# A change to a kernel

A Trainium2 kernel in raw Bass. Each change is traced through the code before it is run; then its result is given, and at the end why.

## The inputs

From the reference program:

~~~python
kernel_name = 'mk_adaln_d1_jaxref_r8_a32c88'
~~~

The reference program's inputs, by name, type and shape:

~~~text
L0_attn_hidden_states: float32 [4, 512, 512]
L0_attn_Wq: float32 [4096, 512]
L0_attn_Wkr: float32 [512, 512]
L0_attn_Wdk: float32 [512, 512]
L0_attn_Wupk: float32 [512, 512]
L0_attn_Wupv: float32 [1024, 512]
L0_attn_Wo: float32 [512, 4096]
L0_ffn_router_weight: float32 [64, 512]
L0_ffn_router_bias: float32 [64]
L0_ffn_expert_bias: float32 [64, 512]
L0_c: float32 [4, 512]
L0_wmod: float32 [512, 3072]
~~~

## The kernel

This version passes the check below. Parts that the changes do not touch are left out, as marked.

~~~python
from contextlib import ExitStack
import numpy as np
import concourse.bass as bass
from concourse import mybir
F32 = mybir.dt.float32
F32R = mybir.dt.float32r
ALU = mybir.AluOpType
ACT = mybir.ActivationFunctionType
P = 128
BATCH, SEQ, HID = 4, 512, 512
HEADS, KV, HD = 32, 8, 128
GROUP = HEADS // KV
LOW = 64
ROPE_HALF = 32
EXPERTS = 64
CH = HID // P
QT = SEQ // P
TILES = BATCH * QT
STEPS = BATCH * GROUP
NOPE = HD - 2 * ROPE_HALF
KVC = NOPE + HD
CAUSAL = P * QT * (QT + 1) // 2
SCALE = 1.0 / float(np.sqrt(np.float32(HD)))
EPS = 1e-5
MASKED = -1e30
LOWEST = -3e38
CHUNKS = ["wo0", "wo1", "wo2", "wo3", "wk", "wq0", "wv", "wq1", "wq2", "wq3"]
CHUNK_STEP = {1: [0, 1], 2: [2], 3: [3], 10: [4, 5], 11: [6], 12: [7], 13: [8], 14: [9]}
HALVES = [(3, 2), (1, 0)]
FIRST_CHUNKS = CHUNKS[4:]
def q_offset(qt):
    return P * qt * (qt + 1) // 2
KEY_ORDER = [0, 1, 3, 2]
KEY_OFFSET = {0: 0, 1: 512, 3: 896, 2: 1024}
class Mark:
    def __init__(self, ctx, nc, name, per=1, stride=STEPS, start=0):
        self.sem, self.per, self.stride, self.start = ctx.enter_context(nc.semaphore(name)), per, stride, start
    def up(self, instruction):
        instruction.then_inc(self.sem, 1)
    def wait(self, engine, t, n=None):
        g, k = t
        n = self.per if n is None else n
        constant = self.start + self.per * k + n
        if isinstance(g, int):
            value = self.per * self.stride * g + constant
            if value > 0:
                engine.wait_ge(self.sem, value)
        else:
            assert constant > 0
            engine.wait_ge(self.sem, g * (self.per * self.stride) + constant)
class Count:
    def __init__(self, ctx, nc, name):
        self.sem, self.value = ctx.enter_context(nc.semaphore(name)), 0
    def up(self, instruction, by=1):
        instruction.then_inc(self.sem, by)
        self.value += by
        return self.value
    def wait(self, engine, value=None):
        engine.wait_ge(self.sem, self.value if value is None else value)
def build(nc, A, out):
    pe, act, dve, pool, sp = nc.tensor, nc.scalar, nc.vector, nc.gpsimd, nc.sync
    ctx = ExitStack()
    with ctx:
        def mark(name, per=1, stride=STEPS, start=0):
            return Mark(ctx, nc, name, per, stride, start)
        def count(name):
            return Count(ctx, nc, name)
        base = (nc.sbuf_base + 63) // 64 * 64
        class Region:
            def __init__(self, start):
                self.at = start
            def take(self, name, shape, dt=F32):
                t = nc.alloc_sbuf_tensor_at(name, shape, dt, offset=self.at)
                self.at += (4 * int(np.prod(shape[1:])) + 31) // 32 * 32
                return t
        whole = Region(base)
        ident = whole.take("ident", [P, P])
# ... lines 78 to 82 left out
        stage = [whole.take(f"stage{i}", [P, HID]) for i in range(2)]
        attention_only = whole.at
# ... lines 85 to 90 left out
        OT = [whole.take(f"OT_{p}", [P, GROUP, SEQ], F32R) for p in ("hi", "lo")]
        PT = [whole.take(f"PT_{p}", [P, CAUSAL], F32R) for p in ("hi", "lo")]
# ... lines 93 to 96 left out
        kv_raw = whole.take("kv_raw", [P, SEQ])
        wait_slot = whole.take("wait_slot", [P, QT])
        rot_c = whole.take("rot_c", [P, SEQ])
        rot_s = whole.take("rot_s", [P, SEQ])
        row_max, neg_max, row_sum, row_inv = (
            [whole.take(f"{n}{i}", [P, QT]) for i in range(2)] for n in ("row_max", "neg_max", "row_sum", "row_inv"))
        assert whole.at <= nc.sbuf_usable_end
        pro = Region(shared)
# ... lines 105 to 122 left out
        bank = {n: ctx.enter_context(nc.psum_tensor(f"bank_{n}", [P, 512], F32))
                for n in ("ta", "tb", "s3", "s2", "s1", "q", "pv", "x")}
        wc_d = nc.dram_tensor("wc_scratch", [KV, P, CH, KVC], F32).ap()
        mod_d = nc.dram_tensor("mod_scratch", [4, BATCH, HID], F32).ap()
# ... lines 127 to 135 left out
        dve_pro, dve_mod, dve_ln, dve_xn, dve_h = (count("dve_pro"), count("dve_mod"), count("dve_ln"),
                                                   count("dve_xn"), count("dve_h"))
# ... lines 138 to 140 left out
        def load_wmod(j):
            if j >= 2:
                pe_mod.wait(sp, j - 1)
            d_wmod[j % 2].up(sp.dma_start(wmod[j % 2][:], wmod_v[j]), 16)
        def load_wup(n):
            if n >= 2:
                pe_comb.wait(act, CH * (n - 1))
            d_wup[n % 2].up(act.dma_start(wup[n % 2][:], A["wup"][n]), 16)
# ... lines 149 to 160 left out
        n = dve_pro.up(dve.tensor_scalar(c_exp[:], c_exp[:], 1.0, None, ALU.add))
        dve_pro.wait(dve, n)
        n = dve_pro.up(dve.reciprocal(c_exp[:], c_exp[:]))
        dve_pro.wait(dve, n)
        silu_ready = dve_pro.up(dve.tensor_tensor(c_silu[:], c_in[:], c_exp[:], ALU.mult))
        dve_pro.up(dve.memset(power[:], -0.5))
# ... lines 167 to 281 left out
        pool_w = mark("pool_w", 1, len(CHUNKS))
        d_w = [ctx.enter_context(nc.semaphore(f"d_w{i}")) for i in range(2)]
        parts = [2 if c == "wk" else 1 for c in CHUNKS]
        FIRST = len(FIRST_CHUNKS)
        def chunk_event(i):
            return FIRST + i
# ... lines 288 to 292 left out
        def first_dma_value(i):
            return 16 * sum(parts[4 + j] for j in range(i % 2, i + 1, 2))
# ... lines 295 to 330 left out
        pe_qp = mark("pe_qp")
# ... lines 332 to 346 left out
        dve_s = mark("dve_s", 2)
        dve_nm = mark("dve_nm", 2)
        dve_ri = mark("dve_ri", 2)
        dve_r = mark("dve_r")
# ... lines 351 to 353 left out
        dve_y = mark("dve_y", QT, BATCH, start=1)
# ... lines 355 to 358 left out
        def passes(hi_lo_a, hi_lo_b):
            return [(hi_lo_a[0], hi_lo_b[1]), (hi_lo_a[1], hi_lo_b[0]), (hi_lo_a[0], hi_lo_b[0])]
        def unit_of(t):
            return t[0], t[1] // GROUP
        def before(t, n=1):
            return t[0], t[1] - n
        def q_proj(t):
            g, k = t
            b, h = (k // GROUP) % BATCH, k % GROUP
            dve_r.wait(pe, before(t))
            if b == 0:
                i = CHUNKS.index(f"wq{h}")
                shift = 0 if k < STEPS else 1
                pool_w.wait(pe, (g, len(CHUNKS) * (shift - 1) + chunk_event(i)), 1)
            for c in range(CH):
                for n, (w, x) in enumerate(passes(wq, hT)):
                    mm = pe.matmul(bank["q"][:], w[:, h, c, :], x[:, b * CH + c, :],
                                   start=(c == 0 and n == 0), stop=(c == CH - 1 and n == 2))
            pe_qp.up(mm)
        def q_rope(t, k_first=False):
            pe_qp.wait(dve, t)
            pool_q.wait(dve, before(t))
            if t[1] % GROUP == 1 or k_first:
                pool_ka.wait(dve, unit_of(t))
            dve.tensor_tensor(rot_c[:], bank["q"][:], cos_t[:], ALU.mult)
            dve.tensor_tensor(rot_s[0:64, :], bank["q"][64:128, :], sin_t[64:128, :], ALU.mult)
            dve_r.up(dve.tensor_tensor(rot_s[64:128, :], bank["q"][0:64, :], sin_t[0:64, :], ALU.mult))
            dve_r.wait(pool, t)
            pool_a.up(pool.tensor_tensor(rot_c[:], rot_c[:], rot_s[:], ALU.add))
# ... lines 388 to 404 left out
        def k_proj(u):
            dve_y.wait(pe, before(u, 2))
            pe_k.up(project(u, wk, "wk"))
        def v_proj(u):
            act_kn.wait(pe, u)
            pe_v.up(project(u, wv, "wv"))
# ... lines 411 to 415 left out
        def k_rope(u, last_q):
            ps = bank["x"]
            pe_k.wait(dve, u)
            pool_a.wait(dve, last_q)
            dve.tensor_tensor(kv_raw[:], ps[:], cos_t[:], ALU.mult)
            dve.tensor_tensor(rot_s[0:32, :], ps[64:96, :], sin_t[64:96, :], ALU.mult)
            dve_kr.up(dve.tensor_tensor(rot_s[64:96, :], ps[0:32, :], sin_t[0:32, :], ALU.mult))
            dve_kr.wait(pool, u)
            pool_ka.up(pool.tensor_tensor(kv_raw[:], kv_raw[:], rot_s[:], ALU.add))
        def k_nope(u):
            pool_ka.wait(act, u)
            act.activation(kv_raw[32:64, :], bank["x"][32:64, :], ACT.Copy)
            act_kn.up(act.activation(kv_raw[96:128, :], bank["x"][96:128, :], ACT.Copy))
# ... lines 429 to 434 left out
        def v_transpose(u):
            act_vraw.wait(pe, u)
            for j in range(QT):
                mm = pe.transpose(bank["x"][:, j * P:(j + 1) * P], kv_raw[:, j * P:(j + 1) * P], ident[:])
            pe_vt.up(mm)
        v_flat = [w[:].rearrange("p j d -> p (j d)") for w in v]
        def v_split_hi(u):
            pe_vt.wait(act, u)
            pe_pv.wait(act, (u[0], GROUP * u[1] - 1))
            act_v.up(act.activation(v_flat[0], bank["x"][:], ACT.Copy))
        def v_split_lo(u):
            act_v.wait(dve, u)
            dve_v.up(dve.tensor_tensor(v_flat[1], bank["x"][:], v_flat[0].bitcast(F32), ALU.subtract))
        score_bank = {3: bank["s3"][:, 0:512], 2: bank["s2"][:, 0:384], 1: bank["s1"][:, 0:256],
                      0: bank["s1"][:, 256:384]}
        QUERY_ORDER = [3, 2, 1, 0]
        def scores(t):
            pool_q.wait(pe, t)
            if t[1] % GROUP == 0:
                pool_k.wait(pe, unit_of(t))
            dve_s.wait(pe, before(t))
            for qt in QUERY_ORDER:
                for n, (q, k) in enumerate(passes(qT[t[1] % 2], kT)):
                    mm = pe.matmul(score_bank[qt], q[:, qt * P:(qt + 1) * P], k[:, 0:(qt + 1) * P],
                                   start=(n == 0), stop=(n == 2))
                pe_s.up(mm)
        def row(t, qt):
            return probs[t[1] % 2][:, q_offset(qt):q_offset(qt + 1)]
        def mask_and_max(t, half):
# ... lines 464 to 473 left out
            dve_nm.up(dve.tensor_scalar(neg_max[m][:, cols], row_max[m][:, cols], -SCALE, None, ALU.mult))
        def exponentials(t, half):
            m = t[1] % 2
            dve_nm.wait(act, t, half + 1)
            for qt in HALVES[half]:
                ins = act.activation(row(t, qt), row(t, qt), ACT.Exp, bias=neg_max[m][:, qt:qt + 1], scale=SCALE,
                                     accum_out=row_sum[m][:, qt:qt + 1])
            act_exp.up(ins)
        def invert_sums(t, half):
            m = t[1] % 2
            cols = slice(HALVES[half][1], HALVES[half][0] + 1)
            act_exp.wait(dve, t, half + 1)
            dve_ri.up(dve.reciprocal(row_inv[m][:, cols], row_sum[m][:, cols]))
        def normalise(t, half):
            dve_ri.wait(act, t, half + 1)
            for qt in HALVES[half]:
                ins = act.activation(row(t, qt), row(t, qt), ACT.Copy, scale=row_inv[t[1] % 2][:, qt:qt + 1])
            if half:
                act_norm.up(ins)
        T_PARTS = [("ta", [0]), ("tb", [1, 3]), ("ta", [2])]
        def transpose_part(t, n):
            name, keys = T_PARTS[n]
            start = KEY_OFFSET[keys[0]]
            if n == 0:
                act_norm.wait(pe, t)
                dve_t.wait(pe, before(t))
            if n == 2:
                dve_t.wait(pe, t, 1)
            for kb in keys:
                for qt in range(kb, QT):
                    o = KEY_OFFSET[kb] - start + (qt - kb) * P
                    mm = pe.transpose(bank[name][:, o:o + P], row(t, qt)[:, kb * P:(kb + 1) * P], ident[:])
            pe_t.up(mm)
# ... lines 507 to 510 left out
        def split_part(t, n):
            at, size = part_range(n)
            pe_t.wait(act, t, n + 1)
            act_t.up(act.activation(PT[0][:, at:at + size], bank[T_PARTS[n][0]][:, 0:size], ACT.Copy))
            act_t.wait(dve, t, n + 1)
            dve_t.up(dve.tensor_tensor(PT[1][:, at:at + size], bank[T_PARTS[n][0]][:, 0:size],
                                       PT[0][:, at:at + size].bitcast(F32), ALU.subtract))
        def values(t, first_unit=False):
            h = t[1] % GROUP
            dve_t.wait(pe, t)
            if h == 0:
                dve_v.wait(pe, unit_of(t))
                dve_y.wait(pe, before(unit_of(t)), 3)
            else:
                dve_o.wait(pe, before(t))
            for kb in KEY_ORDER:
                for n, (a, p) in enumerate(passes(v, PT)):
                    mm = pe.matmul(bank["pv"][:, kb * P:SEQ], a[:, kb, :],
                                   p[:, KEY_OFFSET[kb]:KEY_OFFSET[kb] + (QT - kb) * P],
                                   start=(kb == 0 and n == 0), stop=(kb == KEY_ORDER[-1] and n == 2))
            pe_pv.up(mm)
        def o_split_hi(t):
            pe_pv.wait(act, t)
            act_o.up(act.activation(OT[0][:, t[1] % GROUP, :], bank["pv"][:], ACT.Copy))
        def o_split_lo(t):
            h = t[1] % GROUP
            act_o.wait(dve, t)
            dve_o.up(dve.tensor_tensor(OT[1][:, h, :], bank["pv"][:], OT[0][:, h, :].bitcast(F32), ALU.subtract))
        def out_proj(u, last=False):
            dve_o.wait(pe, (u[0], GROUP * u[1] + GROUP - 1))
            if u[1] == 0:
                pool_w.wait(pe, (u[0], chunk_event(3)), 1)
            for j in range(QT):
                ps = bank["pv" if j % 2 == 0 else "x"]
                if j == 1 and not last:
                    dve_v.wait(pe, (u[0], u[1] + 1))
                if j >= 2:
                    dve_y.wait(pe, u, j - 1)
                for h in range(GROUP):
                    for n, (o, w) in enumerate(passes(OT, wo)):
                        mm = pe.matmul(ps[:], o[:, h, j * P:(j + 1) * P], w[:, h, :],
                                       start=(h == 0 and n == 0), stop=(h == GROUP - 1 and n == 2))
                pe_op.up(mm)
        def add_out(u):
            for j in range(QT):
                ps = bank["pv" if j % 2 == 0 else "x"]
                i = (u[1] % BATCH) * QT + j
                pe_op.wait(dve, u, j + 1)
                dve_y.up(dve.tensor_tensor(y[:, i, :], ps[:], y[:, i, :], ALU.add))
        def step(g, k, last=False, first=False):
            t, u = (g, k), (g, k // GROUP)
            h = k % GROUP
            has1, has3 = not last or k + 1 < STEPS, not last or k + 3 < STEPS
            more = not last or u[1] + 1 < BATCH
            nxt1, nxt3, prev, un = (g, k + 1), (g, k + 3), (g, k - 1), (g, u[1] + 1)
            nxt2 = (g, k + 2)
            has2 = not last or k + 2 < STEPS
            transpose_part(t, 0)
            transpose_part(t, 1)
            if has1:
                scores(nxt1)
            transpose_part(t, 2)
            if has3:
                q_proj(nxt3)
            if h == 0 and not first:
                out_proj(before(u))
            if more and h == 1:
                k_proj(un)
            if more and h == 2:
                v_proj(un)
            if more and h == 3:
                v_transpose(un)
            values(t)
            split_part(t, 0)
            split_part(t, 1)
            if not first:
                o_split_hi(prev)
            if h == 0:
                v_split_hi(u)
            if more and h == 2:
                k_nope(un)
            if more and h == 3:
                v_raw(un)
            if has2 and not first:
                q_split(nxt2)
            if more and h == 2:
                k_split(un)
            split_chunks(g, k, last)
            if has1:
                mask_and_max(nxt1, 0)
                exponentials(nxt1, 0)
                mask_and_max(nxt1, 1)
            split_part(t, 2)
            if not first:
                o_split_lo(prev)
            if h == 0:
                v_split_lo(u)
            if has1:
                exponentials(nxt1, 1)
                for half in (0, 1):
                    invert_sums(nxt1, half)
                    normalise(nxt1, half)
            if has3:
                q_rope(nxt3)
            if more and h == 1:
                k_rope(un, nxt3)
            if h == 0 and not first:
                add_out(before(u))
        def split_chunks(g, k, last):
            for i in CHUNK_STEP.get(k, []):
                name = CHUNKS[i]
                if last and i >= 4:
                    continue
                def free(name=name):
                    if name[:2] == "wo":
                        pe_pv.wait(act, (g, 0))
                    elif name == "wv":
                        pe_v.wait(act, (g, BATCH - 1))
                    elif name == "wk":
                        pe_k.wait(act, (g, BATCH - 1))
                    else:
                        pe_qp.wait(act, (g, STEPS - GROUP + int(name[2])))
                chunk_split(name, i % 2, dma_value(g, i), (g, chunk_event(i)), free)
        def group_loads(g, last=False):
            for i, name in enumerate(CHUNKS):
                if last and i >= 4:
                    break
                def stage_free(i=i):
                    pool_w.wait(sp, (g, chunk_event(i) - 2), 1)
                chunk_load(g if i < 4 else g + 1, name, i % 2, stage_free)
        ready = [layer_norm(0)]
# ... lines 642 to 655 left out
        for w in d_wc:
            w.wait(sp)
        for i, name in enumerate(FIRST_CHUNKS):
            def stage_free(i=i):
                if i >= 2:
                    pool_w.wait(sp, (0, i - 2), 1)
            chunk_load(0, name, i % 2, stage_free)
            chunk_split(name, i % 2, first_dma_value(i), (0, i), lambda: None)
# ... lines 664 to 671 left out
        dve_pro.wait(dve, rot_clear)
        d_const.wait(dve)
        dve_y.wait(dve, (0, -1))
        zero = (0, 0)
        k_proj(zero)
# ... lines 677 to 686 left out
        for half in (0, 1):
            mask_and_max(zero, half)
            exponentials(zero, half)
        for half in (0, 1):
# ... lines 691 to 702 left out
        for k in range(1, STEPS):
            step(KV - 1, k, last=True)
        final = (KV - 1, STEPS - 1)
        o_split_hi(final)
        o_split_lo(final)
        out_proj((KV - 1, BATCH - 1), last=True)
        add_out((KV - 1, BATCH - 1))
        ffn = Region(attention_only)
        gate1, shift2, scale2, gate2 = (
            [ffn.take(f"{n}{b}", [P, HID]) for b in range(BATCH)] for n in ("gate1_", "shift2_", "scale2_", "gate2_"))
        experts = ffn.take("experts", [EXPERTS, HID])
        router = ffn.take("router", [P, CH, EXPERTS])
        router_bias = ffn.take("router_bias", [P, EXPERTS])
        NB = 3
        x_in = [ffn.take(f"x_in{i}", [P, HID]) for i in range(NB)]
        h2 = [ffn.take(f"h2_{i}", [P, HID]) for i in range(NB)]
        h2T = [ffn.take(f"h2T_{i}", [P, CH, P]) for i in range(NB)]
        res = [ffn.take(f"res{i}", [P, HID]) for i in range(NB)]
        bn6 = [ffn.take(f"bn6_{i}", [P, 8]) for i in range(NB)]
        small = [ffn.take(f"small{i}", [P, 16]) for i in range(NB)]
        top8 = [ffn.take(f"top8_{i}", [P, 8]) for i in range(NB)]
        logit = [ffn.take(f"logit{i}", [P, EXPERTS]) for i in range(NB)]
        rest = [ffn.take(f"rest{i}", [P, EXPERTS]) for i in range(NB)]
        weight = [ffn.take(f"weight{i}", [P, EXPERTS]) for i in range(NB)]
        weightT = [ffn.take(f"weightT{i}", [EXPERTS, P]) for i in range(NB)]
        half = ffn.take("half", [P, 1])
        assert ffn.at <= nc.sbuf_usable_end
        d_ffn, d_xin, d_out = count("d_ffn"), [count(f"d_xin{i}") for i in range(NB)], [count(f"d_out{i}") for i in range(NB)]
        f = {n: count(f"f_{n}") for n in ("dve", "pool", "act", "pe")}
        dve_y.wait(sp, (KV - 1, BATCH - 1))
        pool_w.wait(sp, (KV - 1, chunk_event(3)), 1)
        for n, tiles in enumerate((gate1, shift2, scale2, gate2)):
            for b in range(BATCH):
                d_ffn.up(sp.dma_start(tiles[b][:], mod_d[n, b:b + 1, :].broadcast_to([P, HID])), 16)
        d_ffn.up(sp.dma_start(experts[:], A["eb"]), 16)
        d_ffn.up(sp.dma_start(router[:], A["rw"]), 16)
        d_ffn.up(sp.dma_start(router_bias[:], A["rb"].broadcast_to([P, EXPERTS])), 16)
        dve_y.wait(dve, (KV - 1, BATCH - 1))
        f["dve"].up(dve.memset(half[:], -0.5))
        for e in (dve, pool, pe, act):
            dve_y.wait(e, (KV - 1, BATCH - 1))
            d_ffn.wait(e)
        def self_wait(engine, name):
            f[name].wait(engine)
        x_rows = A["x"].rearrange("(i p) n -> i p n", p=P)
        out_rows = out.rearrange("(i p) n -> i p n", p=P)
        done = {}
        def load_x(i):
            if i >= NB:
                sp.wait_ge(f["dve"].sem, done[("x1", i - NB)])
            d_xin[i % NB].up(sp.dma_start(x_in[i % NB][:], x_rows[i]), 16)
        def ffn_norm(i):
            b, m = i // QT, i % NB
            load_x(i)
            yi, s = y[:, i, :], small[m]
            f["dve"].up(dve.tensor_tensor(yi, yi, gate1[b][:], ALU.mult))
            self_wait(dve, "dve")
            d_xin[m].wait(dve)
            done[("x1", i)] = f["dve"].up(dve.tensor_tensor(yi, yi, x_in[m][:], ALU.add))
            self_wait(dve, "dve")
            if i >= NB:
                dve.wait_ge(f["dve"].sem, done[("out", i - NB)])
            f["dve"].up(dve.bn_stats(bn6[m][:, 0:6], yi))
            self_wait(dve, "dve")
            f["dve"].up(dve.bn_aggr(s[:, 0:2], bn6[m][:, 0:6]))
            f["dve"].wait(pool)
            f["pool"].up(pool.tensor_scalar(s[:, 2:3], s[:, 1:2], EPS, None, ALU.add))
            self_wait(pool, "pool")
            f["pool"].up(pool.tensor_tensor(s[:, 3:4], s[:, 2:3], half[:], ALU.pow))
            f["pool"].wait(dve)
            if i >= NB:
                dve.wait_ge(f["pe"].sem, done[("h2T", i - NB)])
            f["dve"].up(dve.tensor_scalar(h2[m][:], yi, s[:, 0:1], s[:, 3:4], ALU.subtract, ALU.mult))
            f["dve"].wait(pool)
            f["pool"].up(pool.tensor_tensor(h2[m][:], h2[m][:], scale2[b][:], ALU.mult))
            self_wait(pool, "pool")
            done[("h2", i)] = f["pool"].up(pool.tensor_tensor(h2[m][:], h2[m][:], shift2[b][:], ALU.add))
        def ffn_router(i):
            m = i % NB
            ps, pl = bank["ta" if i % 2 == 0 else "tb"], bank["s3" if i % 2 == 0 else "s2"]
            pe.wait_ge(f["pool"].sem, done[("h2", i)])
            if i >= 2:
                pe.wait_ge(f["act"].sem, done[("h2T_copy", i - 2)])
                pe.wait_ge(f["dve"].sem, done[("logit", i - 2)])
            for c in range(CH):
                mm = pe.transpose(ps[:, c * P:(c + 1) * P], h2[m][:, c * P:(c + 1) * P], ident[:])
            done[("h2T", i)] = f["pe"].up(mm)
            f["pe"].wait(act)
            done[("h2T_copy", i)] = f["act"].up(act.activation(h2T[m][:].rearrange("p c t -> p (c t)"), ps[:], ACT.Copy))
            f["act"].wait(pe)
            for c in range(CH):
                mm = pe.matmul(pl[:, 0:EXPERTS], h2T[m][:, c, :], router[:, c, :], start=(c == 0), stop=(c == CH - 1))
            done[("logits_mm", i)] = f["pe"].up(mm)
            f["pe"].wait(dve)
            s = small[m]
            done[("logit", i)] = f["dve"].up(dve.tensor_tensor_reduce(
                logit[m][:], pl[:, 0:EXPERTS], router_bias[:], 1.0, LOWEST, ALU.add, ALU.max, s[:, 4:5]))
            self_wait(dve, "dve")
            f["dve"].up(dve.tensor_scalar(s[:, 5:6], s[:, 4:5], -1.0, None, ALU.mult))
            f["dve"].wait(act)
            f["act"].up(act.activation(logit[m][:], logit[m][:], ACT.Exp, bias=s[:, 5:6], accum_out=s[:, 6:7]))
            f["act"].wait(dve)
            f["dve"].up(dve.reciprocal(s[:, 7:8], s[:, 6:7]))
            f["dve"].up(dve.max(top8[m][:], logit[m][:]))
            self_wait(dve, "dve")
            f["dve"].up(dve.match_replace(rest[m][:], top8[m][:], logit[m][:], 0.0))
            self_wait(dve, "dve")
            f["dve"].up(dve.tensor_tensor(rest[m][:], logit[m][:], rest[m][:], ALU.subtract))
            self_wait(dve, "dve")
            if i >= NB:
                dve.wait_ge(f["pe"].sem, done[("mix", i - NB)])
            done[("weight", i)] = f["dve"].up(dve.tensor_scalar(
                weight[m][:], rest[m][:], s[:, 7:8], 0.0, ALU.mult, ALU.add, accum_out=s[:, 8:9]))
        def ffn_mix(i):
            b, m = i // QT, i % NB
            pw, px = bank["s1" if i % 2 == 0 else "q"], bank["pv" if i % 2 == 0 else "x"]
            pe.wait_ge(f["dve"].sem, done[("weight", i)])
            if i >= 2:
                pe.wait_ge(f["act"].sem, done[("wT", i - 2)])
                pe.wait_ge(f["dve"].sem, done[("mixed", i - 2)])
            f["pe"].up(pe.transpose(pw[0:EXPERTS, 0:P], weight[m][:], ident[:]))
            f["pe"].wait(act)
            done[("wT", i)] = f["act"].up(act.activation(weightT[m][:], pw[0:EXPERTS, 0:P], ACT.Copy))
            f["act"].wait(pe)
            done[("mix", i)] = f["pe"].up(pe.matmul(px[:], weightT[m][:], experts[:], start=True, stop=True))
            f["pe"].wait(dve)
            s = small[m]
            dve.wait_ge(f["pool"].sem, done[("h2", i)])
            if i >= NB:
                d_out[m].wait(dve)
            done[("mixed", i)] = f["dve"].up(dve.scalar_tensor_tensor(
                out=res[m][:], in0=h2[m][:], scalar=s[:, 8:9], in1=px[:], op0=ALU.mult, op1=ALU.add))
            f["dve"].wait(pool)
            f["pool"].up(pool.tensor_tensor(res[m][:], res[m][:], gate2[b][:], ALU.mult))
            f["pool"].wait(dve)
            done[("out", i)] = f["dve"].up(dve.tensor_tensor(res[m][:], res[m][:], y[:, i, :], ALU.add))
            f["dve"].wait(sp)
            d_out[m].up(sp.dma_start(out_rows[i], res[m][:]), 16)
        for i in range(TILES + 2):
            if i < TILES:
                ffn_norm(i)
            if 1 <= i <= TILES:
                ffn_router(i - 1)
            if i >= 2:
                ffn_mix(i - 2)
        for w in d_out:
            w.wait(sp)
def kernel(L0_attn_hidden_states, L0_attn_Wq, L0_attn_Wkr, L0_attn_Wdk, L0_attn_Wupk, L0_attn_Wupv, L0_attn_Wo,
           L0_ffn_router_weight, L0_ffn_router_bias, L0_ffn_expert_bias, L0_c, L0_wmod):
    import concourse.bacc as bacc
    from concourse.bass_utils import run_bass_kernel_spmd
    def lay(a, shape=None):
        a = np.ascontiguousarray(a)
        return a if shape is None else a.reshape(shape)
    upk = np.asarray(L0_attn_Wupk).reshape(KV, NOPE, HID)
    upv = np.asarray(L0_attn_Wupv).reshape(KV, HD, HID)
    up = np.concatenate([upk, upv], axis=1).reshape(KV // 2, 2 * KVC, CH, P).transpose(0, 3, 2, 1)
    inv_freq = 1.0 / 10000.0 ** (np.arange(0, HD, 2, dtype=np.float32) / HD)
    freqs = np.outer(np.arange(SEQ, dtype=np.float32), inv_freq)
    emb = np.concatenate([freqs, freqs], axis=-1)
    sign = np.concatenate([np.ones(HD // 2, np.float32), -np.ones(HD // 2, np.float32)])[:, None]
    causal = np.zeros((P, SEQ), np.float32)
    causal[:, SEQ - P:] = np.where(np.tril(np.ones((P, P), bool)), 0.0, MASKED)
    arrays = {
        "x": lay(L0_attn_hidden_states, (BATCH * SEQ, HID)),
        "c": lay(np.asarray(L0_c).T.reshape(CH, P, BATCH).transpose(1, 0, 2)),
        "wmod": lay(L0_wmod),
        "wq": lay(np.asarray(L0_attn_Wq).reshape(HEADS, HD, CH, P).transpose(0, 3, 2, 1), (HEADS * P, HID)),
        "wkr": lay(np.asarray(L0_attn_Wkr).reshape(KV, 2 * ROPE_HALF, CH, P).transpose(0, 3, 2, 1),
                   (KV * P, CH * 2 * ROPE_HALF)),
        "wdk": lay(L0_attn_Wdk),
        "wup": lay(up),
        "wo": lay(np.asarray(L0_attn_Wo).T),
        "rw": lay(np.asarray(L0_ffn_router_weight).T.reshape(CH, P, EXPERTS).transpose(1, 0, 2)),
        "rb": lay(L0_ffn_router_bias, (1, EXPERTS)),
        "eb": lay(L0_ffn_expert_bias),
        "cos": lay(np.cos(emb).astype(np.float32).T),
        "sin": lay(np.sin(emb).astype(np.float32).T * sign),
        "mask": causal,
        "ident": np.eye(P, dtype=np.float32),
    }
    nc = bacc.Bacc("TRN2", target_bir_lowering=False, num_devices=1)
    aps = {n: nc.dram_tensor(f"in_{n}", a.shape, F32, kind="ExternalInput").ap() for n, a in arrays.items()}
    out = nc.dram_tensor("out_y", (BATCH * SEQ, HID), F32, kind="ExternalOutput").ap()
    build(nc, aps, out)
    r = run_bass_kernel_spmd(nc, [{f"in_{n}": a for n, a in arrays.items()}], core_ids=[0])
    return r.results[0]["out_y"].reshape(BATCH, SEQ, HID)
~~~

## The check

Each version is built for the chip and then run in the instruction-level simulator with its race detector on. The run must end, and the outputs must be finite and agree with the reference within bounds. A version can fail by a data race, a semaphore race, a deadlock, NaN or inf, wrong values, a read of memory that it has not written, or a refusal by the build. The simulator fills memory that was never written with NaN and refuses most reads of bytes that still belong to an earlier tile. The race detector takes semaphore waits and drains, with what follows from them, as order. Queue order serves between TensorE's matmuls and transposes, except in the row-tile case below; on another engine it does not order a compute instruction's write after an earlier compute instruction's read, whatever the distance. It also counts as data races, when nothing orders them, two engines on one PSUM bank and 32-partition quadrant, reads included; two matmuls from different row tiles of one tiling mode into one bank and quadrant; and two Pool instructions in which different Q7 cores both read or both write the same 16 partitions, the cores being counted from each operand's start partition. A wait on an engine's compute instruction covers its earlier compute instructions. Most reads of SBUF or PSUM bytes last written under another tensor's name are refused, padding included.

## Change 1, to the kernel above

~~~diff
--- before.py
+++ after.py
@@ -65,6 +65,7 @@
             return Mark(ctx, nc, name, per, stride, start)
         def count(name):
             return Count(ctx, nc, name)
+        F_RING, W_RING = 5, 4
         base = (nc.sbuf_base + 63) // 64 * 64
         class Region:
             def __init__(self, start):
@@ -81,7 +82,8 @@
         y = whole.take("y", [P, TILES, HID])
         modT = whole.take("modT", [P, 2, CH, BATCH])
         stage = [whole.take(f"stage{i}", [P, HID]) for i in range(2)]
-        attention_only = whole.at
+        hi_start = whole.at
+        lo_start = hi_start + 4 * BATCH * CH * SEQ
         hT = [whole.take(f"hT_{p}", [P, BATCH * CH, SEQ], F32R) for p in ("hi", "lo")]
         wq = [whole.take(f"wq_{p}", [P, GROUP, CH, HD], F32R) for p in ("hi", "lo")]
         wk = [whole.take(f"wk_{p}", [P, CH, HD], F32R) for p in ("hi", "lo")]
@@ -100,7 +102,29 @@
         rot_s = whole.take("rot_s", [P, SEQ])
         row_max, neg_max, row_sum, row_inv = (
             [whole.take(f"{n}{i}", [P, QT]) for i in range(2)] for n in ("row_max", "neg_max", "row_sum", "row_inv"))
+        router_bias = whole.take("router_bias", [P, EXPERTS])
+        small = [whole.take(f"small{i}", [P, 9]) for i in range(F_RING)]
+        top8 = [whole.take(f"top8_{i}", [P, 8]) for i in range(F_RING)]
+        bn6 = [whole.take(f"bn6_{i}", [P, 6]) for i in range(F_RING)]
+        minus_half = whole.take("minus_half", [P, 1])
+        h2_last = whole.take("h2_last", [P, HID])
         assert whole.at <= nc.sbuf_usable_end
+        hT_bytes = 4 * CH * SEQ
+        after0 = Region(lo_start)
+        experts = after0.take("experts", [EXPERTS, HID])
+        router = after0.take("router", [P, CH, EXPERTS])
+        logit, rest, weight = ([after0.take(f"{n}{i}", [P, EXPERTS]) for i in range(W_RING)]
+                               for n in ("logit", "rest", "weight"))
+        weightT = [after0.take(f"weightT{i}", [EXPERTS, P]) for i in range(W_RING)]
+        assert after0.at <= lo_start + hT_bytes
+        after1 = Region(lo_start + hT_bytes)
+        h2 = [after1.take(f"h2_{i}", [P, HID]) for i in range(F_RING - 1)] + [h2_last]
+        gate1, shift2, scale2, gate2 = [], [], [], []
+        for b in range(BATCH):
+            under = Region(hi_start + b * hT_bytes)
+            for tiles, n in ((gate1, "gate1"), (shift2, "shift2"), (scale2, "scale2"), (gate2, "gate2")):
+                tiles.append(under.take(f"{n}_{b}", [P, HID]))
+        x_in, h2T = stage[0], stage[1]
         pro = Region(shared)
         c_in = pro.take("c_in", [P, CH, BATCH])
         c_exp = pro.take("c_exp", [P, CH, BATCH])
@@ -536,11 +560,11 @@
             h = t[1] % GROUP
             act_o.wait(dve, t)
             dve_o.up(dve.tensor_tensor(OT[1][:, h, :], bank["pv"][:], OT[0][:, h, :].bitcast(F32), ALU.subtract))
-        def out_proj(u, last=False):
+        def out_proj(u, last=False, tiles=range(QT)):
             dve_o.wait(pe, (u[0], GROUP * u[1] + GROUP - 1))
             if u[1] == 0:
                 pool_w.wait(pe, (u[0], chunk_event(3)), 1)
-            for j in range(QT):
+            for j in tiles:
                 ps = bank["pv" if j % 2 == 0 else "x"]
                 if j == 1 and not last:
                     dve_v.wait(pe, (u[0], u[1] + 1))
@@ -551,12 +575,167 @@
                         mm = pe.matmul(ps[:], o[:, h, j * P:(j + 1) * P], w[:, h, :],
                                        start=(h == 0 and n == 0), stop=(h == GROUP - 1 and n == 2))
                 pe_op.up(mm)
-        def add_out(u):
-            for j in range(QT):
+        def add_out(u, tiles=range(QT)):
+            for j in tiles:
                 ps = bank["pv" if j % 2 == 0 else "x"]
                 i = (u[1] % BATCH) * QT + j
                 pe_op.wait(dve, u, j + 1)
                 dve_y.up(dve.tensor_tensor(y[:, i, :], ps[:], y[:, i, :], ALU.add))
+        final = (KV - 1, STEPS - 1)
+        class Tiles:
+            def __init__(self, name):
+                self.sem = ctx.enter_context(nc.semaphore(name))
+            def up(self, instruction):
+                instruction.then_inc(self.sem, 1)
+            def wait(self, engine, i):
+                if i >= 0:
+                    engine.wait_ge(self.sem, i + 1)
+        (gated, x1, stat, aggregated, with_eps, root, normed, scaled, shifted, transposed, h2T_copy, logits_done,
+         bias, minus_max, exp_done, top_done, replaced, chosen, weighed, wT, wT_copy, mix_done, mixed, gated2,
+         out_done) = (Tiles(f"f_{n}") for n in (
+             "gated", "x1", "stat", "aggregated", "with_eps", "root", "normed", "scaled", "shifted", "transposed",
+             "h2T", "logits", "bias", "minus_max", "exp", "top", "replaced", "chosen", "weighed", "wT", "wT_copy",
+             "mix", "mixed", "gated2", "out"))
+        d_xin, d_router = count("d_xin"), count("d_router")
+        d_rows = [count(f"d_rows{b}") for b in range(BATCH)]
+        d_out = [count(f"d_out{i}") for i in range(F_RING)]
+        x_rows = A["x"].rearrange("(i p) n -> i p n", p=P)
+        out_rows = out.rearrange("(i p) n -> i p n", p=P)
+        def real(stage):
+            def run(i, *args):
+                if 0 <= i < TILES:
+                    stage(i, *args)
+            return run
+        @real
+        def ffn_load(i):
+            b = i // QT
+            if i == 0:
+                pool_w.wait(sp, (KV - 1, chunk_event(3)), 1)
+                pe_qp.wait(sp, (KV - 1, GROUP - 1))
+                d_router.up(sp.dma_start(experts[:], A["eb"]), 16)
+                d_router.up(sp.dma_start(router[:], A["rw"]), 16)
+                d_router.up(sp.dma_start(router_bias[:], A["rb"].broadcast_to([P, EXPERTS])), 16)
+            x1.wait(sp, i - 1)
+            d_xin.up(sp.dma_start(x_in[:], x_rows[i]), 16)
+            if i % QT == 0:
+                load_rows(b + 1)
+        def load_rows(b):
+            if b < BATCH:
+                pe_qp.wait(sp, (KV - 1, GROUP * b + GROUP - 1))
+                for n, tiles in enumerate((gate1, shift2, scale2, gate2)):
+                    d_rows[b].up(sp.dma_start(tiles[b][:], mod_d[n, b:b + 1, :].broadcast_to([P, HID])), 16)
+        @real
+        def ffn_gate(i):
+            b, j = i // QT, i % QT
+            d_rows[b].wait(pool, 64)
+            dve_y.wait(pool, (KV - 1, b), j + 1)
+            gated.up(pool.tensor_tensor(y[:, i, :], y[:, i, :], gate1[b][:], ALU.mult))
+        @real
+        def ffn_x1(i):
+            gated.wait(dve, i)
+            d_xin.wait(dve, 16 * (i + 1))
+            x1.up(dve.tensor_tensor(y[:, i, :], y[:, i, :], x_in[:], ALU.add))
+        @real
+        def ffn_stats(i):
+            m = i % F_RING
+            x1.wait(dve, i)
+            mixed.wait(dve, i - F_RING)
+            stat.up(dve.bn_stats(bn6[m][:], y[:, i, :]))
+            stat.wait(dve, i)
+            aggregated.up(dve.bn_aggr(small[m][:, 0:2], bn6[m][:]))
+            aggregated.wait(pool, i)
+            with_eps.up(pool.tensor_scalar(small[m][:, 2:3], small[m][:, 1:2], EPS, None, ALU.add))
+            with_eps.wait(pool, i)
+            root.up(pool.tensor_tensor(small[m][:, 3:4], small[m][:, 2:3], minus_half[:], ALU.pow))
+        @real
+        def ffn_norm(i):
+            b, m = i // QT, i % F_RING
+            root.wait(dve, i)
+            if i == 0:
+                pe_qp.wait(dve, (KV - 1, 2 * GROUP - 1))
+            if i >= F_RING:
+                d_out[m].wait(dve, 16 * (i // F_RING))
+            normed.up(dve.tensor_scalar(h2[m][:], y[:, i, :], small[m][:, 0:1], small[m][:, 3:4],
+                                        ALU.subtract, ALU.mult))
+            normed.wait(pool, i)
+            scaled.up(pool.tensor_tensor(h2[m][:], h2[m][:], scale2[b][:], ALU.mult))
+            scaled.wait(pool, i)
+            shifted.up(pool.tensor_tensor(h2[m][:], h2[m][:], shift2[b][:], ALU.add))
+        @real
+        def ffn_transpose(i, ps):
+            shifted.wait(pe, i)
+            for c in range(CH):
+                mm = pe.transpose(bank[ps][:, c * P:(c + 1) * P], h2[i % F_RING][:, c * P:(c + 1) * P], ident[:])
+            transposed.up(mm)
+        @real
+        def ffn_h2T(i, ps):
+            transposed.wait(act, i)
+            logits_done.wait(act, i - 1)
+            h2T_copy.up(act.activation(h2T[:], bank[ps][:], ACT.Copy))
+        @real
+        def ffn_logits(i, ps):
+            h2T_copy.wait(pe, i)
+            d_router.wait(pe, 48)
+            for c in range(CH):
+                mm = pe.matmul(bank[ps][:, 0:EXPERTS], h2T[:, c * P:(c + 1) * P], router[:, c, :],
+                               start=(c == 0), stop=(c == CH - 1))
+            logits_done.up(mm)
+        @real
+        def ffn_bias(i, ps):
+            s, w = small[i % F_RING], i % W_RING
+            logits_done.wait(dve, i)
+            chosen.wait(dve, i - W_RING)
+            d_router.wait(dve, 48)
+            bias.up(dve.tensor_tensor_reduce(logit[w][:], bank[ps][:, 0:EXPERTS], router_bias[:], 1.0, LOWEST,
+                                             ALU.add, ALU.max, s[:, 4:5]))
+            bias.wait(dve, i)
+            minus_max.up(dve.tensor_scalar(s[:, 5:6], s[:, 4:5], -1.0, None, ALU.mult))
+        @real
+        def ffn_exp(i):
+            s, w = small[i % F_RING], i % W_RING
+            minus_max.wait(act, i)
+            exp_done.up(act.activation(logit[w][:], logit[w][:], ACT.Exp, bias=s[:, 5:6], accum_out=s[:, 6:7]))
+        @real
+        def ffn_top(i):
+            s, w, t8 = small[i % F_RING], i % W_RING, top8[i % F_RING]
+            exp_done.wait(dve, i)
+            weighed.wait(dve, i - W_RING)
+            dve.reciprocal(s[:, 7:8], s[:, 6:7])
+            top_done.up(dve.max(t8[:], logit[w][:]))
+            top_done.wait(dve, i)
+            replaced.up(dve.match_replace(rest[w][:], t8[:], logit[w][:], 0.0))
+            replaced.wait(dve, i)
+            chosen.up(dve.tensor_tensor(rest[w][:], logit[w][:], rest[w][:], ALU.subtract))
+            chosen.wait(dve, i)
+            wT.wait(dve, i - W_RING)
+            weighed.up(dve.tensor_scalar(weight[w][:], rest[w][:], s[:, 7:8], 0.0, ALU.mult, ALU.add,
+                                         accum_out=s[:, 8:9]))
+        @real
+        def ffn_weights_T(i, ps):
+            weighed.wait(pe, i)
+            wT.up(pe.transpose(bank[ps][0:EXPERTS, 0:P], weight[i % W_RING][:], ident[:]))
+        @real
+        def ffn_weights_copy(i, ps):
+            wT.wait(act, i)
+            mix_done.wait(act, i - W_RING)
+            wT_copy.up(act.activation(weightT[i % W_RING][:], bank[ps][0:EXPERTS, 0:P], ACT.Copy))
+        @real
+        def ffn_mix(i, ps):
+            wT_copy.wait(pe, i)
+            mix_done.up(pe.matmul(bank[ps][:], weightT[i % W_RING][:], experts[:], start=True, stop=True))
+        @real
+        def ffn_out(i, ps):
+            b, m = i // QT, i % F_RING
+            mix_done.wait(dve, i)
+            shifted.wait(dve, i)
+            mixed.up(dve.scalar_tensor_tensor(out=h2[m][:], in0=h2[m][:], scalar=small[m][:, 8:9],
+                                              in1=bank[ps][:], op0=ALU.mult, op1=ALU.add))
+            mixed.wait(pool, i)
+            gated2.up(pool.tensor_tensor(h2[m][:], h2[m][:], gate2[b][:], ALU.mult))
+            gated2.wait(pool, i)
+            out_done.up(pool.tensor_tensor(h2[m][:], h2[m][:], y[:, i, :], ALU.add))
+            out_done.wait(act, i)
+            d_out[m].up(act.dma_start(out_rows[i], h2[m][:]), 16)
         def step(g, k, last=False, first=False):
             t, u = (g, k), (g, k // GROUP)
             h = k % GROUP
@@ -565,12 +744,19 @@
             nxt1, nxt3, prev, un = (g, k + 1), (g, k + 3), (g, k - 1), (g, u[1] + 1)
             nxt2 = (g, k + 2)
             has2 = not last or k + 2 < STEPS
+            n = k - GROUP - 1 if last and k > GROUP else None
             transpose_part(t, 0)
             transpose_part(t, 1)
             if has1:
+                if n is not None:
+                    bias.wait(pe, n - 3)
+                    wT_copy.wait(pe, n - 4)
+                    mixed.wait(pe, n - 5)
                 scores(nxt1)
             transpose_part(t, 2)
             if has3:
+                if n is not None:
+                    h2T_copy.wait(pe, n - 2)
                 q_proj(nxt3)
             if h == 0 and not first:
                 out_proj(before(u))
@@ -580,9 +766,21 @@
                 v_proj(un)
             if more and h == 3:
                 v_transpose(un)
+            if n is not None:
+                dve_s.wait(pe, nxt1 if has1 else t)
+                ffn_logits(n - 2, "s2")
+                ffn_weights_T(n - 3, "s1")
+                ffn_mix(n - 4, "s3")
             values(t)
+            if n is not None:
+                dve_r.wait(pe, nxt3 if has3 else final)
+                h2T_copy.wait(pe, n - 2)
+                ffn_transpose(n - 1, "q")
             split_part(t, 0)
             split_part(t, 1)
+            if n is not None:
+                ffn_exp(n - 3)
+                ffn_h2T(n - 2, "q")
             if not first:
                 o_split_hi(prev)
             if h == 0:
@@ -605,6 +803,9 @@
                 o_split_lo(prev)
             if h == 0:
                 v_split_lo(u)
+            if n is not None:
+                ffn_top(n - 3)
+                ffn_norm(n - 1)
             if has1:
                 exponentials(nxt1, 1)
                 for half in (0, 1):
@@ -614,8 +815,18 @@
                 q_rope(nxt3)
             if more and h == 1:
                 k_rope(un, nxt3)
+            if n is not None:
+                ffn_bias(n - 2, "s2")
+                ffn_weights_copy(n - 3, "s1")
+                ffn_out(n - 4, "s3")
             if h == 0 and not first:
                 add_out(before(u))
+            if n is not None:
+                ffn_x1(n)
+                ffn_stats(n)
+            if last and k >= GROUP:
+                ffn_gate(k - GROUP)
+                ffn_load(k - GROUP)
         def split_chunks(g, k, last):
             for i in CHUNK_STEP.get(k, []):
                 name = CHUNKS[i]
@@ -669,7 +880,9 @@
             for w in d_mod + d_wc:
                 w.wait(e)
         rot_clear = dve_pro.up(dve.memset(rot_s[:], 0.0))
+        half_ready = dve_pro.up(dve.memset(minus_half[:], -0.5))
         dve_pro.wait(dve, rot_clear)
+        dve_pro.wait(pool, half_ready)
         d_const.wait(dve)
         dve_y.wait(dve, (0, -1))
         zero = (0, 0)
@@ -700,151 +913,36 @@
             for k in range(1, STEPS + 1):
                 step(g, k)
         group_loads(KV - 1, last=True)
+        load_rows(0)
         for k in range(1, STEPS):
             step(KV - 1, k, last=True)
-        final = (KV - 1, STEPS - 1)
         o_split_hi(final)
         o_split_lo(final)
-        out_proj((KV - 1, BATCH - 1), last=True)
-        add_out((KV - 1, BATCH - 1))
-        ffn = Region(attention_only)
-        gate1, shift2, scale2, gate2 = (
-            [ffn.take(f"{n}{b}", [P, HID]) for b in range(BATCH)] for n in ("gate1_", "shift2_", "scale2_", "gate2_"))
-        experts = ffn.take("experts", [EXPERTS, HID])
-        router = ffn.take("router", [P, CH, EXPERTS])
-        router_bias = ffn.take("router_bias", [P, EXPERTS])
-        NB = 3
-        x_in = [ffn.take(f"x_in{i}", [P, HID]) for i in range(NB)]
-        h2 = [ffn.take(f"h2_{i}", [P, HID]) for i in range(NB)]
-        h2T = [ffn.take(f"h2T_{i}", [P, CH, P]) for i in range(NB)]
-        res = [ffn.take(f"res{i}", [P, HID]) for i in range(NB)]
-        bn6 = [ffn.take(f"bn6_{i}", [P, 8]) for i in range(NB)]
-        small = [ffn.take(f"small{i}", [P, 16]) for i in range(NB)]
-        top8 = [ffn.take(f"top8_{i}", [P, 8]) for i in range(NB)]
-        logit = [ffn.take(f"logit{i}", [P, EXPERTS]) for i in range(NB)]
-        rest = [ffn.take(f"rest{i}", [P, EXPERTS]) for i in range(NB)]
-        weight = [ffn.take(f"weight{i}", [P, EXPERTS]) for i in range(NB)]
-        weightT = [ffn.take(f"weightT{i}", [EXPERTS, P]) for i in range(NB)]
-        half = ffn.take("half", [P, 1])
-        assert ffn.at <= nc.sbuf_usable_end
-        d_ffn, d_xin, d_out = count("d_ffn"), [count(f"d_xin{i}") for i in range(NB)], [count(f"d_out{i}") for i in range(NB)]
-        f = {n: count(f"f_{n}") for n in ("dve", "pool", "act", "pe")}
-        dve_y.wait(sp, (KV - 1, BATCH - 1))
-        pool_w.wait(sp, (KV - 1, chunk_event(3)), 1)
-        for n, tiles in enumerate((gate1, shift2, scale2, gate2)):
-            for b in range(BATCH):
-                d_ffn.up(sp.dma_start(tiles[b][:], mod_d[n, b:b + 1, :].broadcast_to([P, HID])), 16)
-        d_ffn.up(sp.dma_start(experts[:], A["eb"]), 16)
-        d_ffn.up(sp.dma_start(router[:], A["rw"]), 16)
-        d_ffn.up(sp.dma_start(router_bias[:], A["rb"].broadcast_to([P, EXPERTS])), 16)
-        dve_y.wait(dve, (KV - 1, BATCH - 1))
-        f["dve"].up(dve.memset(half[:], -0.5))
-        for e in (dve, pool, pe, act):
-            dve_y.wait(e, (KV - 1, BATCH - 1))
-            d_ffn.wait(e)
-        def self_wait(engine, name):
-            f[name].wait(engine)
-        x_rows = A["x"].rearrange("(i p) n -> i p n", p=P)
-        out_rows = out.rearrange("(i p) n -> i p n", p=P)
-        done = {}
-        def load_x(i):
-            if i >= NB:
-                sp.wait_ge(f["dve"].sem, done[("x1", i - NB)])
-            d_xin[i % NB].up(sp.dma_start(x_in[i % NB][:], x_rows[i]), 16)
-        def ffn_norm(i):
-            b, m = i // QT, i % NB
-            load_x(i)
-            yi, s = y[:, i, :], small[m]
-            f["dve"].up(dve.tensor_tensor(yi, yi, gate1[b][:], ALU.mult))
-            self_wait(dve, "dve")
-            d_xin[m].wait(dve)
-            done[("x1", i)] = f["dve"].up(dve.tensor_tensor(yi, yi, x_in[m][:], ALU.add))
-            self_wait(dve, "dve")
-            if i >= NB:
-                dve.wait_ge(f["dve"].sem, done[("out", i - NB)])
-            f["dve"].up(dve.bn_stats(bn6[m][:, 0:6], yi))
-            self_wait(dve, "dve")
-            f["dve"].up(dve.bn_aggr(s[:, 0:2], bn6[m][:, 0:6]))
-            f["dve"].wait(pool)
-            f["pool"].up(pool.tensor_scalar(s[:, 2:3], s[:, 1:2], EPS, None, ALU.add))
-            self_wait(pool, "pool")
-            f["pool"].up(pool.tensor_tensor(s[:, 3:4], s[:, 2:3], half[:], ALU.pow))
-            f["pool"].wait(dve)
-            if i >= NB:
-                dve.wait_ge(f["pe"].sem, done[("h2T", i - NB)])
-            f["dve"].up(dve.tensor_scalar(h2[m][:], yi, s[:, 0:1], s[:, 3:4], ALU.subtract, ALU.mult))
-            f["dve"].wait(pool)
-            f["pool"].up(pool.tensor_tensor(h2[m][:], h2[m][:], scale2[b][:], ALU.mult))
-            self_wait(pool, "pool")
-            done[("h2", i)] = f["pool"].up(pool.tensor_tensor(h2[m][:], h2[m][:], shift2[b][:], ALU.add))
-        def ffn_router(i):
-            m = i % NB
-            ps, pl = bank["ta" if i % 2 == 0 else "tb"], bank["s3" if i % 2 == 0 else "s2"]
-            pe.wait_ge(f["pool"].sem, done[("h2", i)])
-            if i >= 2:
-                pe.wait_ge(f["act"].sem, done[("h2T_copy", i - 2)])
-                pe.wait_ge(f["dve"].sem, done[("logit", i - 2)])
-            for c in range(CH):
-                mm = pe.transpose(ps[:, c * P:(c + 1) * P], h2[m][:, c * P:(c + 1) * P], ident[:])
-            done[("h2T", i)] = f["pe"].up(mm)
-            f["pe"].wait(act)
-            done[("h2T_copy", i)] = f["act"].up(act.activation(h2T[m][:].rearrange("p c t -> p (c t)"), ps[:], ACT.Copy))
-            f["act"].wait(pe)
-            for c in range(CH):
-                mm = pe.matmul(pl[:, 0:EXPERTS], h2T[m][:, c, :], router[:, c, :], start=(c == 0), stop=(c == CH - 1))
-            done[("logits_mm", i)] = f["pe"].up(mm)
-            f["pe"].wait(dve)
-            s = small[m]
-            done[("logit", i)] = f["dve"].up(dve.tensor_tensor_reduce(
-                logit[m][:], pl[:, 0:EXPERTS], router_bias[:], 1.0, LOWEST, ALU.add, ALU.max, s[:, 4:5]))
-            self_wait(dve, "dve")
-            f["dve"].up(dve.tensor_scalar(s[:, 5:6], s[:, 4:5], -1.0, None, ALU.mult))
-            f["dve"].wait(act)
-            f["act"].up(act.activation(logit[m][:], logit[m][:], ACT.Exp, bias=s[:, 5:6], accum_out=s[:, 6:7]))
-            f["act"].wait(dve)
-            f["dve"].up(dve.reciprocal(s[:, 7:8], s[:, 6:7]))
-            f["dve"].up(dve.max(top8[m][:], logit[m][:]))
-            self_wait(dve, "dve")
-            f["dve"].up(dve.match_replace(rest[m][:], top8[m][:], logit[m][:], 0.0))
-            self_wait(dve, "dve")
-            f["dve"].up(dve.tensor_tensor(rest[m][:], logit[m][:], rest[m][:], ALU.subtract))
-            self_wait(dve, "dve")
-            if i >= NB:
-                dve.wait_ge(f["pe"].sem, done[("mix", i - NB)])
-            done[("weight", i)] = f["dve"].up(dve.tensor_scalar(
-                weight[m][:], rest[m][:], s[:, 7:8], 0.0, ALU.mult, ALU.add, accum_out=s[:, 8:9]))
-        def ffn_mix(i):
-            b, m = i // QT, i % NB
-            pw, px = bank["s1" if i % 2 == 0 else "q"], bank["pv" if i % 2 == 0 else "x"]
-            pe.wait_ge(f["dve"].sem, done[("weight", i)])
-            if i >= 2:
-                pe.wait_ge(f["act"].sem, done[("wT", i - 2)])
-                pe.wait_ge(f["dve"].sem, done[("mixed", i - 2)])
-            f["pe"].up(pe.transpose(pw[0:EXPERTS, 0:P], weight[m][:], ident[:]))
-            f["pe"].wait(act)
-            done[("wT", i)] = f["act"].up(act.activation(weightT[m][:], pw[0:EXPERTS, 0:P], ACT.Copy))
-            f["act"].wait(pe)
-            done[("mix", i)] = f["pe"].up(pe.matmul(px[:], weightT[m][:], experts[:], start=True, stop=True))
-            f["pe"].wait(dve)
-            s = small[m]
-            dve.wait_ge(f["pool"].sem, done[("h2", i)])
-            if i >= NB:
-                d_out[m].wait(dve)
-            done[("mixed", i)] = f["dve"].up(dve.scalar_tensor_tensor(
-                out=res[m][:], in0=h2[m][:], scalar=s[:, 8:9], in1=px[:], op0=ALU.mult, op1=ALU.add))
-            f["dve"].wait(pool)
-            f["pool"].up(pool.tensor_tensor(res[m][:], res[m][:], gate2[b][:], ALU.mult))
-            f["pool"].wait(dve)
-            done[("out", i)] = f["dve"].up(dve.tensor_tensor(res[m][:], res[m][:], y[:, i, :], ALU.add))
-            f["dve"].wait(sp)
-            d_out[m].up(sp.dma_start(out_rows[i], res[m][:]), 16)
-        for i in range(TILES + 2):
-            if i < TILES:
-                ffn_norm(i)
-            if 1 <= i <= TILES:
-                ffn_router(i - 1)
-            if i >= 2:
-                ffn_mix(i - 2)
+        last_unit = (KV - 1, BATCH - 1)
+        for n in range(TILES - GROUP - 1, TILES + 4):
+            j = n - (TILES - GROUP - 1)
+            if j < QT:
+                out_proj(last_unit, tiles=[j], last=True)
+                add_out(last_unit, tiles=[j])
+            ffn_exp(n - 3)
+            ffn_h2T(n - 2, "q")
+            ffn_top(n - 3)
+            ffn_norm(n - 1)
+            bias.wait(pe, n - 3)
+            ffn_logits(n - 2, "s2")
+            wT_copy.wait(pe, n - 4)
+            ffn_weights_T(n - 3, "s1")
+            mixed.wait(pe, n - 5)
+            ffn_mix(n - 4, "s3")
+            h2T_copy.wait(pe, min(n - 2, TILES - 1))
+            ffn_transpose(n - 1, "q")
+            ffn_bias(n - 2, "s2")
+            ffn_weights_copy(n - 3, "s1")
+            ffn_out(n - 4, "s3")
+            ffn_x1(n)
+            ffn_stats(n)
+            ffn_gate(n + 1)
+            ffn_load(n + 1)
         for w in d_out:
             w.wait(sp)
 def kernel(L0_attn_hidden_states, L0_attn_Wq, L0_attn_Wkr, L0_attn_Wdk, L0_attn_Wupk, L0_attn_Wupv, L0_attn_Wo,
~~~

### Trace

1. Hunks in order.
- F_RING=5, W_RING=4 are added.
- `attention_only` becomes `hi_start`/`lo_start`.
- New SBUF: router_bias, small, top8, bn6, minus_half, h2_last. Aliases over hT lo batch 0 (experts, router, logit, rest, weight, weightT), hT lo batch 1 (four h2) and hT hi (gate/shift/scale rows). `x_in, h2T = stage[0], stage[1]`.
- `out_proj` and `add_out` gain `tiles`.
- A `Tiles` semaphore class and the FFN stages appear.
- `step` interleaves FFN work for the last group, on banks s1, s2, s3, q.
- `minus_half` is set in the prologue.
- `load_rows(0)` precedes the last loop.
- The old FFN tail goes; a drain loop for n=11..19 replaces it.

2. Space. hT is [128,16,512] at 4 bytes, so 32768 per half and 8192 per batch; `lo_start` matches. after0: experts 2048 + router 1024 + 12×256 + 4×512 = 8192, equal to `hT_bytes`. after1: 4×2048 = 8192. Rows: 4×2048 per batch. `whole` grows by 256+5×64+5×32+5×32+32+2048 = 2976 bytes. Other allocations are left out, so that total cannot be formed here.

3. Do the aliases overwrite live hT? `pe_qp.wait(sp, (KV - 1, GROUP - 1))` asks for 112+4=116, which is q_proj (7,3), the last reader of batch 0. The k_proj and v_proj of batch b are issued in the unit before, earlier on PE. h2 waits on `pe_qp.wait(dve, (KV - 1, 2 * GROUP - 1))`, the last q_proj of batch 1. Each `load_rows(b)` waits on 4b+3. Each alias is written under its own name by DMA, DVE or ACT before it is read. No fault.

4. Is the stage buffer free? `pool_w.wait(sp, (KV - 1, chunk_event(3)), 1)` gives 70+9+1=80. Increments are 6+70+4=80, so all splits are counted. `chunk_split` itself is left out. h2T is written by ACT after `transposed`, which follows `shifted` on Pool, which is later than those splits.

5. Rings. small and bn6 of tile i reuse slot i−5: `mixed.wait(dve, i - F_RING)` covers their readers. logit waits `chosen` i−4, rest waits `weighed` i−4, weight waits `wT` i−4, weightT waits `mix_done` i−4, h2T waits `logits_done` i−1, x_in waits `x1` i−1. `dve.reciprocal` has no increment, but `chosen.wait` covers it before `weighed` reads column 7. The h2 slots wait on `d_out`, with 16·(i//5) increments by then. These hold.

6. Does scores collide with FFN reads of s1, s2, s3? At step n, PE waits bias n−3, wT_copy n−4 and mixed n−5 before scores; those are exactly the FFN readers issued in the previous step. After scores, `dve_s.wait(pe, nxt1 if has1 else t)` holds FFN writes until the softmax reads are over, as far as `mask_and_max`, partly left out, shows. Bank q is similar: `dve_r.wait(pe, nxt3 ...)` comes before ffn_transpose, and `h2T_copy.wait(pe, n - 2)` before the next q_proj.

7. First trips. With last set, `n = k - GROUP - 1` only for k>4. At k=4, n is None and the step ends with ffn_gate(0) and ffn_load(0). At k=5, n=0: x1 and stats of tile 0. At k=6, n=1: ffn_norm(0) and ffn_transpose(0). At k=7, n=2: ffn_h2T(0), ffn_logits(0), then ffn_bias(0) on DVE. In k=5..7, h is 1, 2, 3, so no out_proj runs. PE's new dve_s wait depends on mask_and_max, whose printed predecessors on DVE need only work already issued. These trips proceed.

8. Middle trip k=8: t=(7,8), u=(7,2), h=0, n=3. PE order is transposes, scores, transpose part 2, q_proj, then `if h == 0 and not first: out_proj(before(u))`, and only after that `ffn_logits(n - 2, "s2")`, which is ffn_logits(1). DVE order late in the step is q_rope, then `ffn_bias(n - 2, "s2")`, ffn_out(−1) (skipped), then `add_out(before(u))`. Can out_proj finish before add_out starts?

9. Out_proj((7,1)) has j=0 on pv and j=1 on x. For j=1, `dve_v.wait(pe, (u[0], u[1] + 1))` is met by v_split_lo((7,2)), which comes earlier on DVE. At j=2, `dve_y.wait(pe, u, j - 1)` runs with n=1: value 4·4·7 + 1 + 4·1 + 1 = 118. dve_y has its starting 1, then 4 per unit. Units through (7,0) are 29, giving 117. Value 118 is therefore add_out((7,1)) tile 0, and nothing else increments dve_y.

10. That add_out sits on DVE behind ffn_bias(1). `@real` lets i=1 run. Its first wait, `logits_done.wait(dve, i)`, asks for 2. Only ffn_logits(0), in step 7, has incremented, so the semaphore stands at 1. The second increment is ffn_logits(1), on PE after out_proj's j=2 and j=3. So PE waits for add_out j=0 on DVE, and DVE waits for logits on PE behind that wait. ScalarE and VectorE queues are FIFO, and PE reorders only LDWEIGHTS, with matmuls in program order, so neither side can pass its wait.

11. Could the cycle be escaped by an earlier count? The only `logits_done.up` is in `ffn_logits`, called once per step after out_proj, and once per drain trip. The drain is issued later still. The unchanged pairing of out_proj with add_out was safe because DVE work in front of add_out needed PE work issued before out_proj: q_rope needs q_proj, v_split_lo needs v_transpose. The inserted ffn_bias, along with the DVE half of ffn_out, breaks this. At k=12, n=7, ffn_bias(5) and ffn_out(3) would repeat it.

12. Drain loop. There `out_proj(..., tiles=[j])` is followed by `add_out(..., tiles=[j])` ahead of the FFN stages on both queues, so the same cycle does not exist; the fault belongs to `step`. The n=11 trip gates tile 12 after dve_y of unit 3 tile 0, which is consistent.

13. Weighing. Rings, aliases and bank handoffs trace as ordered up to k=8. The SBUF total is unseen, a smaller doubt about the build. The PE–DVE cycle at (7,8) does not depend on timing or on left-out lines: out_proj's third tile needs add_out's first, and add_out is queued behind a wait for logits queued after out_proj. The forecast is a deadlock.

Verdict before the run: it deadlocks (chance of passing: 3 in 100).

### Result

The version deadlocked.

~~~text
DeadlockException: Deadlock detected!
simulate(): machine quiescent with 47 timeline(s) still parked — deadlock:
  core 0 I-5560: parked on SemWait { wait: SyncWait { sync_type: semaphore, id: 161, ant_name: Some("dve_y"), wait_mode: sem_ge_imm, wait_value: Some(118), wait_reg: None }, receive_overhead_ns: 29 }
  core 0 I-5578: parked on DeviceAc
~~~

## Trying a fix

Steps 8 to 10 found this: the parked dve_y wait for 118 needs add_out of (7,1), queued behind ffn_bias(1). Put add_out before ffn_bias on DVE. Separately, the drain's n=19 trip runs bias.wait(pe, 16), asking for 17 where TILES gives 16 increments; clamp it.

~~~diff
--- before.py
+++ after.py
@@ -816,11 +816,10 @@
             if more and h == 1:
                 k_rope(un, nxt3)
+            if h == 0 and not first:
+                add_out(before(u))
             if n is not None:
                 ffn_bias(n - 2, "s2")
                 ffn_weights_copy(n - 3, "s1")
                 ffn_out(n - 4, "s3")
-            if h == 0 and not first:
-                add_out(before(u))
-            if n is not None:
                 ffn_x1(n)
                 ffn_stats(n)
@@ -929,5 +928,5 @@
             ffn_top(n - 3)
             ffn_norm(n - 1)
-            bias.wait(pe, n - 3)
+            bias.wait(pe, min(n - 3, TILES - 1))
             ffn_logits(n - 2, "s2")
             wT_copy.wait(pe, n - 4)
~~~

DVE work ahead of add_out then needs only PE work issued before out_proj, so steps 8 and 12 proceed and ffn_logits follows. The clamped wait asks for 16, which is reached. No bank or ring use moves: add_out touches only pv, x and y. The trip k=15 skips the waits beside scores, but its dve_t wait should cover those readers. Left-out lines and races that the deadlock hid are the remaining risk. Chance of passing: 82 in 100.

The patched version passed the check.

The run confirms that the two hunks together end the deadlock and keep the values right; neither was tested alone, and the patched version was not run on a chip. The patch cures both faults with no added wait. The FFN interleaving stays whole; in the trips k=8 and k=12 `ffn_bias` now queues behind `add_out`, and at k=12 so does the DVE part of `ffn_out`, which at k=8 is skipped. The clamp could also stand in `Tiles.wait`.

## Why change 1 failed

The rule comes from the code and the Trainium skill's TensorE page: VectorE is strict FIFO, and TensorE pulls only LDWEIGHTS ahead, so neither queue can pass its wait. A chip would hang too. In the kernel before the change no FFN work stood in front of `add_out`.

For the second fault: a wait for at least a count can never pass when it asks for more than the increments issued in total.

The trace in hindsight. Steps 8 to 10 decided it. One false step: step 12 says "the fault belongs to `step`". The drain loop has its own hang in its last trip; the step ran n=11 and left that trip out, and step 13 inherits the omission. The patched version clamps the wait to 16. Steps 4 and 6 rested partly on left-out `chunk_split` and `mask_and_max`, and step 2 left the SBUF total open; the runs show that the build accepted the space.

To carry over. When stages are interleaved into a loop where one engine's block waits on another's increments, list each queue's order and check that no new wait stands in front of an increment that the other engine needs before it can satisfy that wait. Run a drain loop's last trip against the total number of increments.
